# A change to a kernel

A Trainium2 kernel in raw Bass. Each change is traced through the code before it is run; then its result is given, and at the end why.

## The inputs

From the reference program:

~~~python
kernel_name = 'mk_gps_d1_gnn_r8_a03f8e'
~~~

The reference program's inputs, by name, type and shape:

~~~text
x: float32 [6250, 256]
src: int32 [106250]
dst: int32 [106250]
L0_gnn_W: float32 [256, 256]
L0_gnn_a_src: float32 [8, 32]
L0_gnn_a_dst: float32 [8, 32]
L0_mix_Wqkv: float32 [1536, 256]
L0_mix_Wout: float32 [256, 512]
L0_mix_bout: float32 [256]
L0_ffn_gate_w: float32 [256, 16]
L0_ffn_gate_b: float32 [16]
L0_ffn_w1: float32 [16, 256, 512]
L0_ffn_b1: float32 [16, 512]
L0_ffn_w2: float32 [16, 512, 256]
L0_ffn_b2: float32 [16, 256]
L0_ffn_gamma: float32 [256]
L0_ffn_beta: float32 [256]
~~~

## The kernel

This version passes the check below. Parts that the changes do not touch are left out, as marked.

~~~python
from contextlib import ExitStack, contextmanager
import numpy as np
import concourse.bass as bass
from concourse import mybir
P = 128
N, C = 6250, 256
HEADS, HD = 8, 32
MH, MD = 8, 64
INNER = MH * MD
NE = 106250
EXPERTS, FF, TOPK = 16, 512, 2
EPS = 1e-5
TILES = -(-N // P)
# ... lines 14 to 16 left out
UNROLL = 16
ROUNDS = -(-(ETILES + TILES - 1) // UNROLL)
PAIRS = ROUNDS * UNROLL
PCH = -(-PAIRS // P)
ECH = -(-ETILES // P)
NO_NODE = 1 << 20
# ... lines 23 to 33 stand in the diff
XROW = C + 1
F32, I32, U32 = mybir.dt.float32, mybir.dt.int32, mybir.dt.uint32
ALU = mybir.AluOpType
ACT = mybir.ActivationFunctionType
X = mybir.AxisListType.X
class Steps:
    def __init__(self, engine, sem):
        self.engine, self.sem, self.n, self.base = engine, sem, 0, 0
    def done(self, instruction):
        self.go(instruction)
        self.engine.wait_ge(self.sem, self.base + self.n)
    def at(self, base):
        self.base, self.n = base, 0
    def go(self, instruction):
        self.n += 1
        instruction.then_inc(self.sem, 1)
@contextmanager
def by_two(engine, start, end):
    with engine.Fori(start // 2, end // 2) as half:
        yield half * 2
# ... lines 54 to 65 left out
def is_group_last(g):
    return isinstance(g, int) and g == GROUPS - 1
def starts(t0):
    return isinstance(t0, int) and t0 == 0
def spread(ap, n):
    return ap.unsqueeze(2).to_broadcast([ap.shape[0], ap.shape[1], n])
def over(ap, n):
    return ap.unsqueeze(1).to_broadcast([ap.shape[0], n, ap.shape[1]])
def build(nc, x, src, dst, gnn_W, a_src, a_dst, Wqkv, Wout, bout, gate_w, gate_b, w1, b1, w2, b2,
          gamma, beta, out):
    ctx = ExitStack()
    with ctx:
# ... lines 78 to 90 left out
        bank = [ctx.enter_context(nc.psum_tensor(f"bank{i}", [P, 512], F32)) for i in range(8)]
        dve_on = sem("dve_on")
        pool_on = sem("pool_on")
        ident = sb("ident", [P, P])
        iota = sb("iota", [P, P])
        ones = sb("ones", [P, P])
# ... lines 97 to 107 left out
        mixG = sb("mixG", [P, 2, C])
        bout_row = sb("bout_row", [1, C])
# ... lines 110 to 115 left out
        work_f, acc_f = flat(work), flat(acc)
        def layer_stats(dve, steps, tiles=slice(0, TILES)):
# ... lines 118 to 131 left out
        with ExitStack() as stage:
            def tmp(name, shape, dt=F32):
                return stage.enter_context(nc.sbuf_tensor(name, shape, dt))
# ... lines 135 to 174 left out
            with nc.Block() as block:
                @block.sync
                def _(sp):
# ... lines 178 to 185 left out
                    for q, rows in enumerate((src_rows, dst_rows)):
                        sp.dma_start(rows[ETILES - 1:ETILES, :], last_rows[0:1, q, :]).then_inc(tail_out, 16)
# ... lines 188 to 201 left out
                def _(act):
# ... lines 203 to 206 left out
                    act.dma_start(bout_row[:, :], bout.rearrange("(a c) -> a c", a=1)).then_inc(w_in, 16)
                    for q, a in enumerate((a_src, a_dst)):
                        act.dma_start(a_bc[:, q, :], a.rearrange("h d -> (h d)").partition_broadcast(P)).then_inc(bc_in, 16)
                    for f in range(6):
# ... lines 211 to 213 left out
                        act.copy(to, bank[f][:, :]).then_inc(su_act, 1)
                @block.gpsimd
                def _(pool):
# ... lines 217 to 219 left out
                    pool.sem_inc(padded, 1)
# ... lines 221 to 231 left out
                    pool.sem_inc(consts, 1)
                    pool.memset(acc_f, 0.0).then_inc(su_pool, 1)
                    pool.wait_ge(tk_ready, 1)
                    for c in range(PCH):
                        at = bass.IndirectOffsetOnAxis(ap=tki[:, c:c + 1], axis=0)
                        pool.indirect_dma_start(dst_g[:, c, :], None, dst_rows, at).then_inc(dst_got, 16)
                        pool.indirect_dma_start(src_g[:, c, :], None, src_rows, at).then_inc(src_got, 16)
# ... lines 239 to 241 left out
                def _(pe):
# ... lines 243 to 256 left out
                    pe.matmul(bank[6][:, 0:2 * TILES], ones[:, :], cnt[:, :], start=True, stop=True).then_inc(counts_sum, 1)
# ... lines 258 to 264 left out
                def _(dve):
                    steps = Steps(dve, su_dve)
                    steps.done(dve.memset(ends[:, ECH - 1, :], NO_NODE))
                    dve.sem_inc(padded, 1)
# ... lines 269 to 293 left out
                    dve.sem_inc(tk_ready, 1)
                    steps.done(dve.tensor_scalar(joff[:, :], jk[:, :], float(TILES - 1), float(EXT), ALU.min, ALU.mult))
                    dve.sem_inc(tk_ready, 1)
# ... lines 297 to 315 left out
                    dve.sem_inc(cols_f, 1)
# ... lines 317 to 323 left out
        with ExitStack() as stage:
            def tmp(name, shape, dt=F32):
                return stage.enter_context(nc.sbuf_tensor(name, shape, dt))
# ... lines 327 to 340 left out
            with nc.Block() as block:
# ... lines 342 to 395 left out
                def _(act):
                    act.wait_ge(var_ready, 1)
                    act.activation(rstd[:, :], rstd[:, :], ACT.Sqrt).then_inc(sqrted, 1)
                    def move(t0, b):
# ... lines 400 to 405 left out
                        act.copy(work_f[:, bass.ds(t * EXT, EXT)], bank[2 + b][:, 0:EXT]).then_inc(proj_kept, 1)
                    each_tile(act, move)
        with ExitStack() as stage:
            def tmp(name, shape, dt=F32):
                return stage.enter_context(nc.sbuf_tensor(name, shape, dt))
# ... lines 411 to 422 left out
            with nc.Block() as block:
                @block.vector
                def _(dve):
# ... lines 426 to 433 left out
                    dve.tensor_scalar(diag[:, :], ident[0:2 * HEADS, 0:2 * HEADS], ext1[:, 0:1], None,
                                      ALU.mult).then_inc(diag_ready, 1)
                    dve.wait_ge(amax_ready, 1)
                    steps.done(dve.tensor_copy(amax[:, :], bank[1][:, 0:2 * HEADS]))
                    dve.tensor_tensor(wexp[:, :, :], alpha, over(amax[:, 0:HEADS], TILES), ALU.subtract).then_inc(wexp_in, 1)
# ... lines 439 to 441 left out
                    with dve.Fori(0, TILES) as t:
                        rows = work_f[:, bass.ds(t * EXT, C)].rearrange("p (h d) -> p h d", d=HD)
                        dve.tensor_tensor(rows, rows, spread(wexp_f[:, bass.ds(t * HEADS, HEADS)], HD),
                                          ALU.mult).then_inc(rows_ready, 1)
                @block.tensor
                def _(pe):
                    pe.wait_ge(ext_ready, 1)
                    pe.transpose(bank[0][0:2 * HEADS, 0:P], ext2[:, :], ident[:, :]).then_inc(ext_turned, 1)
# ... lines 450 to 465 left out
        with ExitStack() as stage:
            def tmp(name, shape, dt=F32):
                return stage.enter_context(nc.sbuf_tensor(name, shape, dt))
# ... lines 469 to 497 left out
            with nc.Block() as block:
                @block.gpsimd
                def _(pool):
                    def gathers(r):
                        for s in range(UNROLL):
# ... lines 503 to 505 left out
                            pool.sem_inc(pool_on, 1)
# ... lines 507 to 512 left out
                def _(act):
# ... lines 514 to 518 left out
                    def keys_values(r):
# ... lines 520 to 523 left out
                        act.copy(v_n[:, :], VB[:, :]).then_inc(v_moved, 1)
# ... lines 525 to 532 left out
                def _(sp):
                    def load(r):
                        sp.dma_start(kv_x[:, :], xnT_d[bass.ds(r, 1), :, :].rearrange("a p c -> p (a c)")).then_inc(kvx_in, 16)
# ... lines 536 to 540 left out
                def _(pe):
                    pe.sem_inc(rows_used, UNROLL)
                    pe.sem_inc(summed, 4)
                    pe.sem_inc(k_ready, 1)
# ... lines 545 to 589 left out
                def _(dve):
                    dve.memset(zeros[:, :], 0.0).then_inc(zeros_set, 1)
                    dve.memset(dotsS[:, :, :], 0.0).then_inc(zeros_set, 1)
                    regs = [dve.alloc_register(f"at{s}") for s in range(UNROLL)]
# ... lines 594 to 597 left out
                    def add(k, s):
                        at = dve.snap(regs[s], min_val=0, max_val=(TILES - 1) * EXT)
# ... lines 600 to 604 left out
                    def kv_var_of(r):
                        dve.wait_ge(squared, r + 1)
                        steps.done(dve.tensor_reduce(kv_var[:, :], squares[:, :].rearrange("p (g d) -> p g d", d=MD), X, ALU.add))
                        dve.tensor_scalar(kv_var[:, :], kv_var[:, :], 1.0 / MD, EPS, ALU.mult, ALU.add).then_inc(var_in, 1)
                    def scale_k(r):
# ... lines 610 to 613 left out
                        dve.tensor_tensor(k_n[:, :].rearrange("p (g d) -> p g d", d=MD),
                                          KB[:, :].rearrange("p (g d) -> p g d", d=MD), spread(k_scale[:, :], MD),
                                          ALU.mult).then_inc(k_ready, 1)
# ... lines 617 to 643 left out
                    dve.tensor_copy(mixG[:, :, :].rearrange("p a c -> p (a c)"), bank[7][:, :]).then_inc(g_moved, 1)
# ... lines 645 to 647 left out
        with ExitStack() as stage2:
# ... lines 649 to 655 left out
            with ExitStack() as stage:
                def tmp(name, shape, dt=F32):
                    return stage.enter_context(nc.sbuf_tensor(name, shape, dt))
# ... lines 659 to 662 left out
                x_t = part_of_big(G * C, "p (i c) -> p i c", i=G)
                xnT_t = part_of_big(G * C, "p (i c) -> p i c", i=G)
                stage_x = part_of_big(G * 2 * XROW, "p (i q c) -> p i q c", i=G, q=2)
                gate = tmp("gate", [P, 2, EXPERTS])
                gate_b_row = tmp("gate_b_row", [1, EXPERTS])
                b1_raw = tmp("b1_raw", [EXPERTS * FC, P])
                rsum = tmp("rsum", [P, TILES, HEADS])
                gat = tmp("gat", [P, 2, C])
                stat = tmp("stat", [P, G, 6])
                mv = tmp("mv", [P, G, 2])
                rs = tmp("rs", [P, G])
                row2 = tmp("row2", [P, G, C])
                row2T = tmp("row2T", [P, 2, C])
                logits = tmp("logits", [P, G, EXPERTS])
                top8 = tmp("top8", [P, G, 8])
                top8i = tmp("top8i", [P, G, 8], U32)
                topf = tmp("topf", [P, 2, G])
                gap = tmp("gap", [P, G])
                duo = tmp("duo", [P, 2, G])
# ... lines 682 to 692 left out
                x_got = [sem(f"x_got{i}") for i in range(G)]
                jn_dve, ch_dve = sem("jn_dve"), sem("ch_dve")
                b1_turned, b1_kept = sem("b1_turned"), sem("b1_kept")
                preset = sem("preset")
                mixed = sem("mixed")
                x1_ready = sem("x1_ready")
                var2_ready, sqrt2 = sem("var2_ready"), sem("sqrt2")
                row2_ready, row2_turned, row2T_ready = sem("row2_ready"), sem("row2_turned"), sem("row2T_ready")
                gated, logits_read = sem("gated"), sem("logits_read")
# ... lines 702 to 704 left out
                meta_ready, staged = sem("meta_ready"), sem("staged")
                sent = [sem(f"sent{i}") for i in range(G)]
                def before(i):
                    return 1 if i == 0 else 2
                with nc.Block() as block:
                    @block.sync
                    def _(sp):
                        sp.dma_start(gate[:, :, :], gate_w.rearrange("(c p) e -> p c e", p=P)).then_inc(js_in, 16)
                        sp.dma_start(gate_b_row[:, :], gate_b.rearrange("(a c) -> a c", a=1)).then_inc(js_in, 16)
# ... lines 714 to 716 left out
                        def load(g):
                            for i in range(G):
                                t = g * G + i
                                if not starts(g):
                                    sp.wait_ge(x1_ready, t - G + 3)
                                if is_group_last(g) and i == G - 1:
                                    sp.dma_start(x_t[0:LAST, i, :], x[t * P:N, :]).then_inc(x_got[i], 16)
                                else:
                                    sp.dma_start(x_t[:, i, :], x[bass.ds(t * P, P), :]).then_inc(x_got[i], 16)
                                sp.dma_start(xnT_t[:, i, :], xnT_d[bass.ds(t, 1), :, :].rearrange("a p c -> p (a c)")).then_inc(x_got[i], 16)
                        load(0)
                        with sp.Fori(1, GROUPS - 1) as g:
                            load(g)
                        load(GROUPS - 1)
                        sp.wait_ge(js_in, 80)
# ... lines 732 to 794 stand in the diff
                        pool.iota(node[:, :], pattern=[[1, 1]], base=0, channel_multiplier=1, **kw)
                        pool.iota(carry[:, :], pattern=[[REGION, EXPERTS]], base=0, channel_multiplier=0, **kw)
                        pool.memset(both[:, G, :], 0.0)
                        pool.iota(dest[:, :, :], pattern=[[2 * P, G], [1, 2]], base=0, channel_multiplier=2, **kw).then_inc(preset, 1)
                        def send(g):
                            pool.wait_ge(meta_ready, g + 1)
                            for i in range(G):
                                pool.wait_ge(staged, g * G + i + 1)
                                pool.sem_inc(pool_on, 1)
                                for q in range(2):
                                    pool.indirect_dma_start(slots_x, bass.IndirectOffsetOnAxis(ap=slot[:, q, i:i + 1], axis=0),
                                                            stage_x[:, i, q, :], None, bounds_check=SLOTS - 1,
                                                            oob_is_err=False).then_inc(sent[i], 16)
                        with pool.Fori(0, GROUPS) as g:
                            send(g)
                        for i in range(G):
                            pool.wait_ge(sent[i], 32 * GROUPS)
                    @block.vector
                    def _(dve):
                        steps = Steps(dve, jn_dve)
                        steps.done(dve.tensor_scalar(rsum[:, :, :], acc[:, :, C:C + HEADS], 1e-16, None, ALU.add))
                        steps.done(dve.reciprocal(rsum[:, :, :], rsum[:, :, :]))
                        dve.wait_ge(preset, 1)
                        steps.done(dve.tensor_scalar(valid[:, :], node[:, :], float(LAST), None, ALU.is_lt))
# ... lines 819 to 866 stand in the diff
                                chosen.go(dve.tensor_tensor(one[:, q, :, :], over(iota[:, 0:EXPERTS], G), spread(topf[:, q, :], EXPERTS), ALU.is_equal))
                            dve.wait_ge(ch_dve, chosen.base + chosen.n)
                            if last_group:
                                for q in range(2):
                                    dve.tensor_scalar(one[:, q, G - 1, :], one[:, q, G - 1, :], valid[:, 0:1], None, ALU.mult).then_inc(masked, 1)
                                dve.wait_ge(masked, 2)
                            chosen.done(dve.tensor_tensor(both[:, 0:G, :], one[:, 0, :, :], one[:, 1, :, :], ALU.add))
                            dve.sem_inc(both_ready, 1)
# ... lines 875 to 888 left out
                            chosen.done(dve.tensor_tensor(carry[:, :], carry[:, :], bank[6][:, G * EXPERTS:P], ALU.add))
                            for q in range(2):
                                chosen.done(dve.tensor_tensor(hit[:, :, :], place[:, :, :], one[:, q, :, :], ALU.mult))
                                chosen.done(dve.tensor_reduce(slot_f[:, q, :], hit[:, :, :], X, ALU.add))
                            if last_group:
                                for q in range(2):
                                    dve.tensor_tensor(slot_f[:, q, G - 1:G], slot_f[:, q, G - 1:G], beyond[:, :], ALU.add).then_inc(masked, 1)
                                dve.wait_ge(masked, 4)
                            chosen.done(dve.tensor_copy(slot[:, :, :], slot_f[:, :, :]))
# ... lines 898 to 910 stand in the diff
            plan = keep_("plan", [1, STILES, 4], I32)
            with ExitStack() as stage:
                def tmp(name, shape, dt=F32):
                    return stage.enter_context(nc.sbuf_tensor(name, shape, dt))
                fill = tmp("fill", [P, XROW])
                fill_at = tmp("fill_at", [1, EXPERTS], I32)
# ... lines 917 to 931 left out
                with nc.Block() as block:
                    @block.gpsimd
                    def _(pool):
# ... lines 935 to 938 left out
                        pool.iota(region0[:, :], pattern=[[REGION, EXPERTS]], base=0, channel_multiplier=0, **kw).then_inc(rt_set, 1)
                    @block.sync
                    def _(sp):
                        regs = [sp.alloc_register(f"fill{e}") for e in range(EXPERTS)]
                        sp.wait_ge(fill_set, 1)
                        sp.dma_start(slots_x[NULL_ROW:SLOTS, :], fill[:, :]).then_inc(filled, 16)
                        sp.wait_ge(fill_at_set, 1)
                        sp.load(regs, fill_at[0:1, :])
                        for e in range(EXPERTS):
                            at = sp.snap(regs[e], min_val=0, max_val=NULL_ROW - P)
                            sp.dma_start(slots_x[bass.ds(at, P), :], fill[:, :]).then_inc(filled, 16)
# ... lines 950 to 955 left out
                    def _(dve):
                        steps = Steps(dve, rt_dve)
                        steps.done(dve.tensor_copy(fill_at[:, :], carry[0:1, :]))
                        dve.sem_inc(fill_at_set, 1)
# ... lines 960 to 979 left out
                        steps.done(dve.tensor_tensor(srow[:, :], srow[:, :], real[:, :], ALU.mult))
                        steps.done(dve.tensor_scalar(plan[:, :, 0], srow[:, :], float(NULL_ROW), None, ALU.add))
                        steps.done(dve.memset(plan[:, :, 3], 0))
            with ExitStack() as stage:
                def tmp(name, shape, dt=F32):
                    return stage.enter_context(nc.sbuf_tensor(name, shape, dt))
                w1_s = big[:, 0:2048].rearrange("p (b c f) -> p b c f", b=2, c=2)
                w2_s = big[:, 2048:4096].rearrange("p (b c f) -> p b c f", b=2, c=4)
                hid = big[:, 4096:5120].rearrange("p (b f s) -> p b f s", b=2, f=4)
# ... lines 989 to 995 stand in the diff
                in_turned, inT_ready = sem("in_turned"), sem("inT_ready")
                h_done, h_ready = sem("h_done"), sem("h_ready")
                y_done, y_ready = sem("y_done"), sem("y_ready")
                y_out = [sem(f"y_out{b}") for b in range(2)]
                x1_shifted = sem("x1_shifted")
                with nc.Block() as block:
                    @block.sync
                    def _(sp):
                        regs = [sp.alloc_register(f"plan_sp{q}") for q in range(3)]
                        def load(s0, b):
                            s = s0 + b
                            sp.load(regs, plan[0:1, bass.ds(s, 1), 0:3].rearrange("p a q -> p (a q)"))
                            r = sp.snap(regs[0], min_val=0, max_val=NULL_ROW)
                            e = sp.snap(regs[1], min_val=0, max_val=EXPERTS - 1)
                            other = sp.snap(regs[2], min_val=0, max_val=1)
                            sp.wait_ge(inT_ready, s + 1)
                            sp.dma_start(in_s[:, b, :], slots_x[bass.ds(r, P), :]).then_inc(in_got[b], 16)
                            sp.wait_ge(h_done, s + 1)
                            sp.dma_start(w1_s[:, b, :, :], w1[bass.ds(e, 1), :, :].rearrange("a (c p) f -> p (a c) f", p=P),
                                         cond=other).then_inc(w1_got[b], 16)
                            sp.wait_ge(y_done, s + 1)
                            sp.dma_start(w2_s[:, b, :, :], w2[bass.ds(e, 1), :, :].rearrange("a (c p) f -> p (a c) f", p=P),
                                         cond=other).then_inc(w2_got[b], 16)
                        with by_two(sp, 0, STILES) as s0:
                            load(s0, 0)
                            load(s0, 1)
                    @block.tensor
                    def _(pe):
                        pe.sem_inc(inT_ready, 2)
                        pe.sem_inc(h_done, 2)
                        pe.sem_inc(y_done, 2)
                        pe.sem_inc(y_ready, 2)
                        def turn(s, b, got):
                            pe.wait_ge(in_got[b], got)
                            for c in range(2):
                                m = pe.transpose(bank[b][:, c * P:(c + 1) * P], in_s[:, b, c * P:(c + 1) * P], ident[:, :])
                            m.then_inc(in_turned, 1)
                        def hidden(s, b, got):
                            pe.wait_ge(inT_ready, s + 3)
                            pe.wait_ge(w1_got[b], got)
                            for f in range(FC):
                                for c in range(2):
                                    m = pe.matmul(bank[2 + b][:, f * P:(f + 1) * P], w1_s[:, b, c, f * P:(f + 1) * P],
                                                  inT[:, b, c * P:(c + 1) * P], start=c == 0, stop=c == 1)
                            m.then_inc(h_done, 1)
                        def down(s, b, got):
                            pe.wait_ge(h_ready, s + 1)
                            pe.wait_ge(w2_got[b], got)
                            pe.wait_ge(y_ready, s + 1)
                            for f in range(FC):
# ... lines 1046 to 1064 stand in the diff
                        down(STILES - 1, 1, 8 * STILES)
                    @block.scalar
                    def _(act):
                        e_reg = act.alloc_register("expert_act")
                        def relu(s0, b):
                            s = s0 + b
                            act.load(e_reg, plan[0:1, bass.ds(s, 1), 1:2].rearrange("p a q -> p (a q)"))
                            e = act.snap(e_reg, min_val=0, max_val=EXPERTS - 1)
# ... lines 1073 to 1082 left out
                    def _(dve):
                        e_reg = dve.alloc_register("expert_dve")
                        def move_in(s, b, m):
                            dve.wait_ge(in_turned, s + 1)
                            dve.wait_ge(h_done, s + 1)
                            dve.tensor_copy(goal[:, m, :], in_s[:, b, C:XROW])
                            dve.tensor_copy(inT[:, b, :], bank[b][:, 0:C]).then_inc(inT_ready, 1)
                        def move_out(s, b, m):
                            dve.load(e_reg, plan[0:1, bass.ds(s, 1), 1:2].rearrange("p a q -> p (a q)"))
                            e = dve.snap(e_reg, min_val=0, max_val=EXPERTS - 1)
                            dve.wait_ge(y_done, s + 3)
# ... lines 1094 to 1108 stand in the diff
                    def _(pool):
                        def send(s, b, m):
                            pool.wait_ge(y_ready, s + 3)
                            pool.sem_inc(pool_on, 1)
                            pool.indirect_dma_start(moe_d, bass.IndirectOffsetOnAxis(ap=goal[:, m, :], axis=0), res[:, b, :], None,
                                                    bounds_check=2 * TILES * P - 1, oob_is_err=False).then_inc(y_out[b], 16)
                        def shift_x1(t):
# ... lines 1116 to 1129 stand in the diff
                        for b in range(2):
                            pool.wait_ge(y_out[b], 8 * STILES)
            with ExitStack() as stage:
                y_got = big[:, 0:2 * G * 2 * C].rearrange("p (b i q c) -> p b i q c", b=2, i=G, q=2)
# ... lines 1134 to 1141 left out
                with nc.Block() as block:
                    @block.sync
                    def _(sp):
                        def load(g):
                            full = G - 1 if g == GROUPS - 1 else G
                            sp.wait_ge(y_used, g + 1)
                            sp.dma_start(y_got[:, g % 2, 0:full, :, :].rearrange("p i q c -> p i (q c)"),
                                         moe_t[g * G:g * G + full, :, :, :].rearrange("t p q c -> p t (q c)")).then_inc(y_in[g % 2], 16)
                            if full < G:
                                sp.dma_start(y_got[0:LAST, g % 2, full, :, :], moe_t[TILES - 1, 0:LAST, :, :]).then_inc(y_in[g % 2], 16)
# ... lines 1152 to 1163 left out
                        sp.wait_ge(o_out, 16 * (GROUPS + 1))
                    @block.scalar
                    def _(act):
                        with act.Fori(0, GROUPS) as g:
# ... lines 1168 to 1171 left out
                            for i in range(G):
                                rows = work_f[:, bass.ds((g * G + i) * EXT, C)]
# ... lines 1174 to 1176 left out
                    def _(pool):
                        with pool.Fori(0, GROUPS) as g:
                            for i in range(G):
                                rows = work_f[:, bass.ds((g * G + i) * EXT, C)]
                                pool.wait_ge(scaled, g * G + i + 1)
                                pool.tensor_tensor(rows, rows, gamma_bc[:, :], ALU.mult).then_inc(stretched, 1)
                    @block.vector
                    def _(dve):
# ... lines 1185 to 1187 left out
                        dve.sem_inc(y_used, 2)
                        def sums(g, b):
                            steps.at(g * STEPS)
                            dve.wait_ge(y_in[b], 8 * (g - b) + 16 + (16 if is_group_last(g) else 0))
                            for q in range(2):
                                for i in range(G):
                                    rows = work_f[:, bass.ds((g * G + i) * EXT, C)]
                                    steps.go(dve.scalar_tensor_tensor(rows, y_got[:, b, i, q, :], share_f[:, bass.ds(g * G + i + q * TILES, 1)],
                                                                      rows, ALU.mult, ALU.add))
                                dve.wait_ge(cb_dve, steps.base + steps.n)
                            dve.sem_inc(y_used, 1)
# ... lines 1199 to 1202 left out
                            dve.wait_ge(cb_dve, steps.base + steps.n)
                            layer_stats(dve, steps, bass.ds(g * G, G))
                            dve.sem_inc(var3_ready, 1)
                            group_rstd, group_mean = rstd[:, bass.ds(g * G, G)], mean[:, bass.ds(g * G, G)]
                            dve.wait_ge(sqrt3, g + 1)
                            dve.sem_inc(dve_on, 1)
                            steps.done(dve.reciprocal(group_rstd, group_rstd))
                            steps.done(dve.scalar_tensor_tensor(group_mean, group_mean, -1.0, group_rstd, ALU.mult, ALU.mult))
                            dve.sem_inc(var3_ready, 1)
                            assert steps.n == STEPS, steps.n
                        def final(g):
                            for i in range(G):
                                t = g * G + i
                                rows = work_f[:, bass.ds(t * EXT, C)]
                                dve.wait_ge(stretched, t + 1)
                                dve.tensor_tensor(rows, rows, acc_f[:, bass.ds(t * EXT, C)], ALU.add).then_inc(o_ready, 1)
# ... lines 1219 to 1245 left out
~~~

## The check

Each version is built for the chip and then run in the instruction-level simulator with its race detector on. The run must end, and the outputs must be finite and agree with the reference within bounds. A version can fail by a data race, a semaphore race, a deadlock, NaN or inf, wrong values, a read of memory that it has not written, or a refusal by the build. The simulator fills memory that was never written with NaN and refuses most reads of bytes that still belong to an earlier tile. The race detector takes semaphore waits and drains, with what follows from them, as order. Queue order serves between TensorE's matmuls and transposes, except in the row-tile case below; on another engine it does not order a compute instruction's write after an earlier compute instruction's read, whatever the distance. It also counts as data races, when nothing orders them, two engines on one PSUM bank and 32-partition quadrant, reads included; two matmuls from different row tiles of one tiling mode into one bank and quadrant; and two Pool instructions in which different Q7 cores both read or both write the same 16 partitions, the cores being counted from each operand's start partition. A wait on an engine's compute instruction covers its earlier compute instructions. Most reads of SBUF or PSUM bytes last written under another tensor's name are refused, padding included.

## Change 1, to the kernel above

~~~diff
--- before.py
+++ after.py
@@ -23,11 +23,11 @@
 EXT = C + 2 * HEADS
 ROW = C + HEADS
 STILES = (N * TOPK + EXPERTS * (P - 1)) // P
-STILES += -(STILES - 2) % 4
+STILES += -(STILES - 2) % 8
 FC = FF // P
 G = 7
 GROUPS = TILES // G
-assert GROUPS * G == TILES and (STILES - 2) % 4 == 0
+assert GROUPS * G == TILES and (TILES - 1) % 4 == 0
 REGION = (TILES + 1) * P
 NULL_ROW = EXPERTS * REGION
 SLOTS = NULL_ROW + P
@@ -732,63 +732,84 @@
                     @block.tensor
                     def _(pe):
                         pe.sem_inc(x1_ready, 2)
-                        pe.sem_inc(logits_read, 2)
+                        pe.sem_inc(logits_read, 1)
                         pe.sem_inc(row2T_ready, 2)
                         pe.wait_ge(js_in, 80)
                         pe.transpose(bank[7][:, 0:EXPERTS * FC], b1_raw[:, :], ident[0:EXPERTS * FC, 0:EXPERTS * FC]).then_inc(b1_turned, 1)
-                        def mix(g):
-                            for i in range(G):
-                                t, b = g * G + i, i % 2
-                                pe.wait_ge(x_got[i], 32 * g + 32)
-                                pe.wait_ge(x1_ready, t + 3 - before(i))
-                                for c in range(2):
-                                    pe.matmul(bank[b][:, 0:C], xnT_t[:, i, c * P:(c + 1) * P], mixG[:, c, :], start=c == 0, stop=False)
-                                pe.matmul(bank[b][:, 0:C], ones[0:1, :], bout_row[:, :], start=False, stop=False)
-                                pe.matmul(bank[b][:, 0:C], ident[:, :], x_t[:, i, :], start=False, stop=True).then_inc(mixed, 1)
-                        def gates(g):
-                            for i in range(G):
-                                t, b = g * G + i, i % 2
-                                pe.wait_ge(row2_ready, t + 1)
-                                pe.wait_ge(logits_read, t + 3 - before(i))
-                                for c in range(2):
-                                    m = pe.transpose(bank[2 + b][:, c * P:(c + 1) * P], row2[:, i, c * P:(c + 1) * P], ident[:, :])
-                                m.then_inc(row2_turned, 1)
-                                pe.wait_ge(row2T_ready, t + 3)
-                                for c in range(2):
-                                    pe.matmul(bank[4 + b][:, 0:EXPERTS], row2T[:, b, c * P:(c + 1) * P], gate[:, c, :], start=c == 0, stop=False)
-                                pe.matmul(bank[4 + b][:, 0:EXPERTS], ones[0:1, :], gate_b_row[:, :], start=False, stop=True).then_inc(gated, 1)
+                        def mix(g, i):
+                            t, b = g * G + i, i % 2
+                            pe.wait_ge(x_got[i], 32 * g + 32)
+                            pe.wait_ge(x1_ready, t + 3 - before(i))
+                            for c in range(2):
+                                pe.matmul(bank[b][:, 0:C], xnT_t[:, i, c * P:(c + 1) * P], mixG[:, c, :], start=c == 0, stop=False)
+                            pe.matmul(bank[b][:, 0:C], ones[0:1, :], bout_row[:, :], start=False, stop=False)
+                            pe.matmul(bank[b][:, 0:C], ident[:, :], x_t[:, i, :], start=False, stop=True).then_inc(mixed, 1)
+                        def turn(g, i):
+                            t, b = g * G + i, i % 2
+                            pe.wait_ge(row2_ready, t + 1)
+                            pe.wait_ge(row2T_ready, t + 3 - before(i))
+                            for c in range(2):
+                                m = pe.transpose(bank[2 + b][:, c * P:(c + 1) * P], row2[:, i, c * P:(c + 1) * P], ident[:, :])
+                            m.then_inc(row2_turned, 1)
+                        def gates(g, i):
+                            t, b = g * G + i, i % 2
+                            out_ = bank[4][:, i * EXPERTS:(i + 1) * EXPERTS]
+                            if i == 0:
+                                pe.wait_ge(logits_read, g + 1)
+                            pe.wait_ge(row2T_ready, t + 3)
+                            for c in range(2):
+                                pe.matmul(out_, row2T[:, b, c * P:(c + 1) * P], gate[:, c, :], start=c == 0, stop=False)
+                            pe.matmul(out_, ones[0:1, :], gate_b_row[:, :], start=False, stop=True).then_inc(gated, 1)
+                        def rank(g):
                             pe.wait_ge(both_ready, g + 1)
                             pe.matmul(bank[6][:, 0:P], below[:, :], both[:, :, :].rearrange("p i e -> p (i e)"), start=True, stop=False)
                             for i in range(G):
                                 m = pe.matmul(bank[6][:, (i + 1) * EXPERTS:P].rearrange("p (i e) -> p i e", e=EXPERTS), ones[:, :],
                                               over(both[:, i, :], G - i), start=False, stop=i == G - 1)
                             m.then_inc(ranked, 1)
-                        mix(0)
-                        with pe.Fori(1, GROUPS) as g:
-                            mix(g)
-                            gates(g - 1)
-                        gates(GROUPS - 1)
+                        def group(g, more):
+                            for i in range(G):
+                                turn(g, i)
+                                if more:
+                                    mix(g + 1, i)
+                                if i > 0:
+                                    gates(g, i - 1)
+                            gates(g, G - 1)
+                            rank(g)
+                        for i in range(G):
+                            mix(0, i)
+                        with pe.Fori(0, GROUPS - 1) as g:
+                            group(g, True)
+                        group(GROUPS - 1, False)
                     @block.scalar
                     def _(act):
                         act.wait_ge(b1_turned, 1)
                         act.copy(b1T[:, :], bank[7][:, 0:EXPERTS * FC]).then_inc(b1_kept, 1)
-                        def put(g):
+                        def root(g):
                             act.wait_ge(var2_ready, g + 1)
                             act.activation(rs[:, :], rs[:, :], ACT.Sqrt).then_inc(sqrt2, 1)
-                            for i in range(G):
-                                t, b = g * G + i, i % 2
-                                act.wait_ge(row2_turned, t + 1)
-                                act.copy(row2T[:, b, :], bank[2 + b][:, 0:C]).then_inc(row2T_ready, 1)
+                        def stage_(g, places):
+                            for i in places:
                                 if not starts(g):
                                     act.wait_ge(sent[i], 32 * g)
                                 for q in range(2):
                                     act.copy(stage_x[:, i, q, 0:C], row2[:, i, :])
-                                act.copy(work_f[:, bass.ds(t * EXT, C)], row2[:, i, :]).then_inc(staged, 1)
+                                act.copy(work_f[:, bass.ds((g * G + i) * EXT, C)], row2[:, i, :]).then_inc(staged, 1)
+                        def group(g, more):
+                            for i in range(G):
+                                act.wait_ge(row2_turned, g * G + i + 1)
+                                act.copy(row2T[:, i % 2, :], bank[2 + i % 2][:, 0:C]).then_inc(row2T_ready, 1)
+                            if more:
+                                root(g + 1)
+                            stage_(g, range(G // 2 + 1))
                             act.wait_ge(e_in, g + 1)
                             act.activation(gap[:, :], gap[:, :], ACT.Exp).then_inc(e_out, 1)
-                        put(0)
-                        with act.Fori(1, GROUPS) as g:
-                            put(g)
+                            stage_(g, range(G // 2 + 1, G))
+                        root(0)
+                        group(0, True)
+                        with act.Fori(1, GROUPS - 1) as g:
+                            group(g, True)
+                        group(GROUPS - 1, False)
                     @block.gpsimd
                     def _(pool):
                         kw = dict(allow_small_or_imprecise_dtypes=True)
@@ -819,48 +840,69 @@
                         steps.done(dve.tensor_scalar(beyond[:, :], node[:, :], float(LAST), float(SLOTS), ALU.is_ge, ALU.mult))
                         rsum_f = rsum[:, :, :].rearrange("p t h -> p (t h)")
                         first = steps.n
-                        def joined(g):
-                            steps.at(first + g * 2 * G)
+                        def sweep(g, join):
+                            if join is not None:
+                                steps.at(first + join * 2 * G)
+                            if g is not None and not starts(g):
+                                dve.wait_ge(staged, g * G)
                             for i in range(G):
-                                t, b = g * G + i, i % 2
-                                rows = acc_f[:, bass.ds(t * EXT, C)]
-                                steps.done(dve.tensor_tensor(gat[:, b, :].rearrange("p (h d) -> p h d", d=HD),
-                                                             rows.rearrange("p (h d) -> p h d", d=HD),
-                                                             spread(rsum_f[:, bass.ds(t * HEADS, HEADS)], HD), ALU.mult))
-                                dve.wait_ge(mixed, t + 1)
-                                steps.done(dve.tensor_tensor(rows, gat[:, b, :], bank[b][:, 0:C], ALU.add))
-                                dve.sem_inc(x1_ready, 1)
+                                if join is not None:
+                                    t, b = join * G + i, i % 2
+                                    rows = acc_f[:, bass.ds(t * EXT, C)]
+                                    steps.go(dve.tensor_tensor(gat[:, b, :].rearrange("p (h d) -> p h d", d=HD),
+                                                               rows.rearrange("p (h d) -> p h d", d=HD),
+                                                               spread(rsum_f[:, bass.ds(t * HEADS, HEADS)], HD), ALU.mult))
+                                if g is not None:
+                                    dve.tensor_scalar(row2[:, i, :], acc_f[:, bass.ds((g * G + i) * EXT, C)], mv[:, i, 0:1],
+                                                      rs[:, i:i + 1], ALU.subtract, ALU.mult).then_inc(row2_ready, 1)
+                                if join is not None:
+                                    if i > 0:
+                                        stats_of(join, i - 1)
+                                        dve.wait_ge(jn_dve, steps.base + 2 * i + 1)
+                                    else:
+                                        dve.wait_ge(jn_dve, steps.base + 1)
+                                    dve.wait_ge(mixed, t + 1)
+                                    dve.tensor_tensor(rows, gat[:, b, :], bank[b][:, 0:C], ALU.add).then_inc(x1_ready, 1)
+                            if join is not None:
+                                stats_of(join, G - 1)
+                        def stats_of(g, i):
+                            t = g * G + i
+                            dve.wait_ge(x1_ready, t + 3)
+                            dve.sem_inc(dve_on, 1)
+                            steps.go(dve.bn_stats(stat[:, i, :], acc_f[:, bass.ds(t * EXT, C)]))
                         chosen = Steps(dve, ch_dve)
-                        CHOICE = 6 * G + 23
-                        def choose(g):
-                            chosen.at(g * CHOICE)
-                            last_group = is_group_last(g)
-                            for i in range(G):
-                                chosen.go(dve.bn_stats(stat[:, i, :], acc_f[:, bass.ds((g * G + i) * EXT, C)]))
-                            dve.wait_ge(ch_dve, chosen.base + chosen.n)
+                        SPREAD, CHOICE = G + 1, 2 * G + 22
+                        def spread_of(g):
+                            if starts(g):
+                                chosen.at(0)
+                            else:
+                                chosen.at(g * (SPREAD + 1) + (g - 1) * CHOICE)
+                            dve.wait_ge(jn_dve, first + (g + 1) * 2 * G)
                             dve.sem_inc(dve_on, 1)
                             for i in range(G):
                                 chosen.go(dve.bn_aggr(mv[:, i, :], stat[:, i, :]))
                             dve.wait_ge(ch_dve, chosen.base + chosen.n)
                             chosen.done(dve.tensor_scalar(rs[:, :], mv[:, :, 1], EPS, None, ALU.add))
                             dve.sem_inc(var2_ready, 1)
+                        def invert(g):
                             dve.wait_ge(sqrt2, g + 1)
+                            dve.sem_inc(dve_on, 1)
                             chosen.done(dve.reciprocal(rs[:, :], rs[:, :]))
-                            if not starts(g):
-                                dve.wait_ge(staged, g * G)
+                        def choose(g):
+                            last_group = is_group_last(g)
+                            chosen.at((GROUPS if last_group else g + 2) * (SPREAD + 1) + g * CHOICE - (0 if last_group else 1))
+                            dve.wait_ge(gated, (g + 1) * G)
+                            chosen.done(dve.tensor_copy(logits[:, :, :].rearrange("p i e -> p (i e)"), bank[4][:, 0:G * EXPERTS]))
+                            dve.sem_inc(logits_read, 1)
                             for i in range(G):
-                                dve.tensor_scalar(row2[:, i, :], acc_f[:, bass.ds((g * G + i) * EXT, C)], mv[:, i, 0:1],
-                                                  rs[:, i:i + 1], ALU.subtract, ALU.mult).then_inc(row2_ready, 1)
+                                chosen.go(dve.max(top8[:, i, :], logits[:, i, :]))
+                            dve.wait_ge(ch_dve, chosen.base + chosen.n)
+                            dve.sem_inc(dve_on, 1)
                             for i in range(G):
-                                dve.wait_ge(gated, g * G + i + 1)
-                                chosen.done(dve.tensor_copy(logits[:, i, :], bank[4 + i % 2][:, 0:EXPERTS]))
-                                dve.sem_inc(logits_read, 1)
-                                chosen.done(dve.max(top8[:, i, :], logits[:, i, :]))
-                                chosen.go(dve.tensor_copy(duo[:, :, i], top8[:, i, 0:2]))
                                 chosen.go(dve.max_index(top8i[:, i, :], top8[:, i, :], logits[:, i, :]))
+                            chosen.go(dve.tensor_copy(duo[:, :, :], top8[:, :, 0:2].rearrange("p i q -> p q i")))
                             dve.wait_ge(ch_dve, chosen.base + chosen.n)
-                            chosen.go(dve.tensor_copy(topf[:, 0, :], top8i[:, :, 0]))
-                            chosen.go(dve.tensor_copy(topf[:, 1, :], top8i[:, :, 1]))
+                            chosen.go(dve.tensor_copy(topf[:, :, :], top8i[:, :, 0:2].rearrange("p i q -> p q i")))
                             chosen.done(dve.tensor_tensor(gap[:, :], duo[:, 1, :], duo[:, 0, :], ALU.subtract))
                             dve.sem_inc(e_in, 1)
                             for q in range(2):
@@ -898,13 +940,20 @@
                             chosen.done(dve.tensor_scalar(dest[:, :, :], dest[:, :, :], float(2 * P * G), None, ALU.add))
                             dve.sem_inc(meta_ready, 1)
                             assert chosen.n == CHOICE, chosen.n
+                            chosen.at(chosen.base + CHOICE)
                         share_f = share[:, :, :].rearrange("p q t -> p (q t)")
-                        joined(0)
-                        joined(1)
-                        choose(0)
-                        with dve.Fori(2, GROUPS) as g:
-                            joined(g)
-                            choose(g - 1)
+                        sweep(None, 0)
+                        spread_of(0)
+                        invert(0)
+                        def group(g):
+                            sweep(g, g + 1)
+                            spread_of(g + 1)
+                            choose(g)
+                            invert(g + 1)
+                        group(0)
+                        with dve.Fori(1, GROUPS - 1) as g:
+                            group(g)
+                        sweep(GROUPS - 1, None)
                         choose(GROUPS - 1)
                         dve.wait_ge(b1_kept, 1)
             b2_bc = keep_("b2_bc", [P, EXPERTS * C])
@@ -989,7 +1038,7 @@
                 in_s = big[:, 5120:5120 + 2 * XROW].rearrange("p (b c) -> p b c", b=2)
                 inT = big[:, 5636:6148].rearrange("p (b c) -> p b c", b=2)
                 res = big[:, 6148:6660].rearrange("p (b c) -> p b c", b=2)
-                goal = tmp("goal", [P, 4, 1], I32)
+                goal = tmp("goal", [P, 8, 1], I32)
                 w1_got = [sem(f"w1_got{b}") for b in range(2)]
                 w2_got = [sem(f"w2_got{b}") for b in range(2)]
                 in_got = [sem(f"in_got{b}") for b in range(2)]
@@ -1046,19 +1095,21 @@
                                 m = pe.matmul(bank[4 + b][:, 0:C], hid[:, b, f, :], w2_s[:, b, f, :], start=f == 0, stop=f == FC - 1)
                             m.then_inc(y_done, 1)
                         turn(0, 0, 16)
+                        turn(1, 1, 16)
                         hidden(0, 0, 16)
-                        turn(1, 1, 16)
+                        turn(2, 0, 32)
                         hidden(1, 1, 16)
+                        turn(3, 1, 32)
                         down(0, 0, 16)
-                        turn(2, 0, 32)
                         def two(s, more):
                             hidden(s, 0, 8 * s + 16)
-                            down(s - 1, 1, 8 * s)
-                            turn(s + 1, 1, 8 * s + 16)
-                            hidden(s + 1, 1, 8 * s + 16)
-                            down(s, 0, 8 * s + 16)
                             if more:
                                 turn(s + 2, 0, 8 * s + 32)
+                            down(s - 1, 1, 8 * s)
+                            hidden(s + 1, 1, 8 * s + 16)
+                            if more:
+                                turn(s + 3, 1, 8 * s + 32)
+                            down(s, 0, 8 * s + 16)
                         with by_two(pe, 2, STILES - 2) as s:
                             two(s, True)
                         two(STILES - 2, False)
@@ -1094,15 +1145,15 @@
                             if not (isinstance(s, int) and s < 2):
                                 dve.wait_ge(y_out[b], 8 * (s - b))
                             dve.tensor_tensor(res[:, b, :], bank[4 + b][:, 0:C], b2_bc[:, bass.ds(e * C, C)], ALU.add).then_inc(y_ready, 1)
-                        def four(s):
-                            for i in range(4):
+                        def eight(s):
+                            for i in range(8):
+                                move_in(s + i + 2, i % 2, (i + 2) % 8)
                                 move_out(s + i, i % 2, i)
-                                move_in(s + i + 2, i % 2, (i + 2) % 4)
                         move_in(0, 0, 0)
                         move_in(1, 1, 1)
-                        four(0)
-                        with dve.Fori(1, (STILES - 2) // 4) as h:
-                            four(h * 4)
+                        eight(0)
+                        with dve.Fori(1, (STILES - 2) // 8) as h:
+                            eight(h * 8)
                         move_out(STILES - 2, 0, 0)
                         move_out(STILES - 1, 1, 1)
                     @block.gpsimd
@@ -1116,14 +1167,14 @@
                             rows = acc_f[:, bass.ds(t * EXT, C)]
                             pool.tensor_tensor(rows, rows, beta_bc[:, :], ALU.add).then_inc(x1_shifted, 1)
                         shift_x1(TILES - 1)
-                        with pool.Fori(0, (TILES - 1) // 2) as h:
-                            for i in range(4):
-                                send(h * 4 + i, i % 2, i)
+                        with pool.Fori(0, (TILES - 1) // 4) as h:
+                            for i in range(8):
+                                send(h * 8 + i, i % 2, i)
                                 if i % 2 == 0:
-                                    shift_x1(h * 2 + i // 2)
-                        with pool.Fori((TILES - 1) // 2, (STILES - 2) // 4) as h:
-                            for i in range(4):
-                                send(h * 4 + i, i % 2, i)
+                                    shift_x1(h * 4 + i // 2)
+                        with pool.Fori((TILES - 1) // 4, (STILES - 2) // 8) as h:
+                            for i in range(8):
+                                send(h * 8 + i, i % 2, i)
                         send(STILES - 2, 0, 0)
                         send(STILES - 1, 1, 1)
                         pool.wait_ge(x1_shifted, TILES)
~~~

### Trace

1. The hunks, in order.
- Constants: `STILES` is padded modulo 8, and the assert now tests `(TILES - 1) % 4`.
- PE, join block: `mix`, `turn`, `gates` and `rank` are interleaved. Logits go to `bank[4]` columns `i*16`. `logits_read` is preset to 1 and counted per group. `turn` waits on `row2T_ready`.
- ACT: split into `root`, `stage_` and `group`. Touches `rs`, `row2T`, `stage_x`, `gap`, `staged`.
- DVE: `sweep`, `stats_of`, `spread_of`, `invert`, `choose`. Touches `jn_dve`, `ch_dve`, `x1_ready`, `stat`, `mv`, `rs`, `row2`.
- DVE order, plus `chosen.at(chosen.base + CHOICE)`.
- `goal` grows to 8 slots.
- Expert block: PE turns run two tiles ahead, DVE puts `move_in` before `move_out` in eights, Pool loops in eights.

2. Constants. TILES = 49 and GROUPS = 7. (12500 + 2032) // 128 = 113. -(111) % 8 = 1 gives STILES = 114, the same as before. 48 % 4 = 0, so the assert holds.

3. `ch_dve` counts. Old per-tile part: G bn_stats, G bn_aggr, 1 add, 1 reciprocal, 4G in the gate loop, 2 `topf` copies and 1 `gap`, which is 6G + 5. That leaves 18 for the untouched tail. The new `choose` has 1 + G + G + 1 + 1 + 1 + 18 = 2G + 22 = 36 = CHOICE. `spread_of` issues 8 and `invert` 1.
- spread_of(0) ends at 8, invert(0) at 9.
- spread_of(1) has base 9 + 0 = 9 and ends at 17.
- choose(0) has base 2·9 − 1 = 17 and ends at 53. invert(1) ends at 54.
- spread_of(2) has base 18 + 36 = 54. choose(1) has base 27 + 36 − 1 = 62.
- choose(5) has base 63 + 180 − 1 = 242 and ends at 278. invert(6) ends at 279. choose(6) has base 63 + 216 = 279.

Every base matches the running count.

4. `jn_dve` and `gat`. A sweep issues mult0, mult1, stats0, mult2, stats1, and so on to stats6, 14 in all. For i > 0, mult_i is number 2i and stats(i−1) is number 2i + 1, so `steps.base + 2 * i + 1` covers both. mult_i rewrites the `gat[:, b]` that add(i−2) read. Trip i−1 ran `stats_of(join, i - 2)` with `wait_ge(x1_ready, t + 3)`, which is that add. At a group edge `stats_of(join, G - 1)` waits for add6. bn_stats(g+1) overwrites `stat` after spread_of(g) waited on `ch_dve` for its bn_aggr reads.

5. Are `mv` and `rs` rewritten while the `row2` ops of sweep(g) still read them? Each `row2` op for place i precedes add_i on DVE, and stats6 follows the last of them. spread_of(g+1) waits `jn_dve ≥ first + (g+2)·14`, and that wait covers earlier DVE instructions. `root(g+1)` follows `var2_ready`, and `invert` waits on `sqrt2` and uses `done`. This path is ordered.

6. `row2`, `row2T` and banks 2/3.
- DVE rewrites `row2` after `staged ≥ g*G`. ACT's stage copies follow all seven `row2_turned` waits, so PE's reads are covered too.
- turn(t) waits `row2T_ready ≥ t + 1` (copy t−2 done). At i = 0 it waits t + 2 (copy t−1, also b = 0).
- ACT overwrites `row2T[:, b]` on `row2_turned ≥ t+1`. On PE, gates(i−2) is issued before turn(i), and matmuls complete in program order. At i = 0 the whole earlier group precedes.

7. `bank[4]`. Each tile opens its group with `start=c == 0` and finishes it before the next tile begins. The Trainium skill, PSUM — Partial Sum Buffer, says that flag clears bits and not data, so finished columns survive. DVE reads 112 columns after `gated ≥ (g+1)*G`. gates(g+1, 0) waits `logits_read ≥ g + 2`, which is the preset 1 plus choose(g)'s completed copy.

8. Is there a cycle in the join block?
- PE runs turn(g,i) then mix(g+1,i). DVE issues `row2_i` before it waits on `mixed`. SP's load needs only `x1_ready` of the previous group.
- ACT `root(g+1)` needs spread_of(g+1), which comes before choose(g). Its Exp wait comes after that.
- `stage_(g)` waits `sent[i] ≥ 32g`, which needs choose(g−1) and stage(g−1), both earlier.
- The `sent` waits for places 4 to 6 now come after `e_out`. Previously the Exp followed all seven `sent` waits, and that ordered choose(g)'s rewrite of `slot` after send(g−1)'s offset reads. The lines holding DVE's `e_out` and `sent` waits (875 to 888) are left out, so this cannot be settled.

9. Expert block, PE and SP. The new order is turn0, turn1, hidden0, turn2, hidden1, turn3, down0, then hidden2, turn4, down1, hidden3, turn5, down2.
- turn(s+2) writes `bank[b]` after hidden(s) waited `inT_ready ≥ s + 3`, which is move_in(s) done.
- turn2 needs SP load(2): `inT_ready ≥ 3`, after load(1), whose `y_done ≥ 2` is met by the preset.
- turn3 needs the input DMA of load(3). That follows load(2)'s w2 wait, `y_done ≥ 3`, which is down(0).
- down0 is issued after turn3 on PE.

10. That cycle, with the quoted lines. In `load`, s = 2: `sp.wait_ge(y_done, s + 1)` is `y_done ≥ 3`. The preset is `pe.sem_inc(y_done, 2)`, and each `down` adds 1, so 3 needs down(0). The wait is unconditional, since `cond=other` sits only on the DMA. SP runs `load(s0, 0)` then `load(s0, 1)` in order, so load(3)'s `dma_start(in_s[:, 1, :], ...)` cannot issue before down(0) ends. PE's `turn(3, 1, 32)` begins with `pe.wait_ge(in_got[1], 32)`. `in_got[1]` has 16 from load(1), and the second 16 comes only from load(3). PE therefore stops at turn3 with down(0) behind it, while SP stops in load(2). Only `down` increments `y_done`. In the old order down(0) came before turn(2), so the wait was met. The SP block is untouched by the diff.

11. The remaining places.
- DVE finishes move_in(2), which needs `h_done ≥ 3`, and then blocks in move_out(0) on `y_done ≥ 3`.
- Pool slots agree with DVE: tile s uses s % 8, and 112 and 113 map to 0 and 1. `shift_x1` covers 0 to 47 plus 48.
- Before the hang, `goal` slots 0 to 2 are each written once, with no reuse.

12. Weighing. The SP/PE cycle of step 10 is certain on every schedule and rests only on printed lines. It occurs at tile 3 of the expert block. The one thing that could come earlier is a race on `slot` in the join block (step 8), which depends on lines left out and is only possible. The forecast is a deadlock: PE waiting for `in_got[1] ≥ 32` and SP waiting for `y_done ≥ 3`.

Verdict before the run: it deadlocks (chance of passing: 2 in 100).

### Result

The version deadlocked.

~~~text
DeadlockException: Deadlock detected!
simulate(): machine quiescent with 9 timeline(s) still parked — deadlock:
  Core 0: PE waits for SP, SP waits for PE.
  The program has branches, so an instruction said to be still to come may never run.
  Core 0: PE is stuck at I-3591 (Matmult, kernel.py:1080): in_got1 (Sem226) is 16 and must be >= 32. SP I-3538 (DMACopy, kernel.py:1061) adds 16 on each pass of its loop, and SP is stuck in that loop at I-3517.
  Core 0: SP is stuck at I-3517 (DMACopy, kernel.py:1066): y_done (Sem231) is 2 and must be >= 3. PE I-3599 (Matmult, kernel.py:1095) would add 1, but comes 6 instructions after I-3591, where PE is stuck; 5 more instructions would add to it.
  Core 0: PL is stuck at I-4205 (EventSemaphore, just before kernel.py:1164): y_ready (Sem232) is 2 and must be >= 3. DVE I-3821 (TensorTensor, kernel.py:1147) would add 1, but comes 1 instruction after I-5727, where DVE is stuck; 17 more instructions would add to it.
  Core 0: ACT is stuck at I-3726 (RegisterAlu, just before kernel.py:1127): h_done (Sem229) is 4 and must be >= 5. PE I-3622 (Matmult, kernel.py:1087) would add 1, but comes 18 instructions after I-3591, where PE is stuck; 3 more instructions would add to it.
  Core 0: DVE is stuck at I-5727 (FusedRegOps, just before kernel.py:1147): y_done (Sem231) is 2 and must be >= 3. PE I-3599 (Matmult, kernel.py:1095) would add 1, but comes 6 instructions after I-3591, where PE is stuck; 5 more instructions would add to it.
~~~

## Trying a fix

Step 10 found it: PE wants `in_got1` at 32, has 16; SP wants `y_done` at 3, has 2. In `two`, `turn(s + 2, ...)` and `turn(s + 3, ...)` likewise precede the `down` that SP needs first. Each turn must follow it; reordering PE keeps SP's buffer waits.

~~~diff
--- before.py
+++ after.py
@@ -1100,15 +1100,15 @@
                         turn(2, 0, 32)
                         hidden(1, 1, 16)
+                        down(0, 0, 16)
                         turn(3, 1, 32)
-                        down(0, 0, 16)
                         def two(s, more):
                             hidden(s, 0, 8 * s + 16)
+                            down(s - 1, 1, 8 * s)
                             if more:
                                 turn(s + 2, 0, 8 * s + 32)
-                            down(s - 1, 1, 8 * s)
                             hidden(s + 1, 1, 8 * s + 16)
+                            down(s, 0, 8 * s + 16)
                             if more:
                                 turn(s + 3, 1, 8 * s + 32)
-                            down(s, 0, 8 * s + 16)
                         with by_two(pe, 2, STILES - 2) as s:
                             two(s, True)
~~~

Every `turn(t)` from tile 3 on now follows `down(t - 3)`, which lets SP leave `load(t - 1)` and fetch tile t. Tile t is still turned before `hidden(t - 1)`, and each semaphore target keeps its value. The eight `goal` slots cover the reuse distance. The remaining risk is a fault that the deadlock hid. Chance of passing: 77 in 100.

The patched version passed the check.

The run confirms that with this PE order the program ends in the simulator, with no race reported and with values within bounds; it was not run on a chip. The patch cures the cycle and gives up a turn's place ahead of `down(t - 3)`. The cause's "Each turn must follow it" holds only while `load` keeps its `y_done` wait ahead of the next `in_s` DMA; splitting `load` is another place to mend. The forecast's `slot` doubt guessed at left-out lines; no race appeared.

## Why change 1 failed

The rule comes from the code: on a queue that issues in order, a load cannot pass a wait whose increment its own consumer issues behind its wait for that load. Before the change `turn(t)` came after `down(t - 2)`, so SP could always reach the next `in_s` DMA.

A chip would hang too (not run): the Trainium skill, DMA: Bandwidth & Descriptors, says a DMA's semaphore wait happens on the issuing sequencer before dispatch.

The trace in hindsight. Steps 9 and 10 decided it, and both hold: step 9 followed the new PE order to the conflict, and step 10 showed that no line could release either side. Step 11's stop of DVE in move_out(0) also holds.

Step 8 rested on left-out lines and guessed that they hold DVE's waits. Its doubt about a race on `slot` is settled for the checker only: the patched version keeps the same join block and passed.

To carry over. When a change makes a consumer engine run further ahead, as with turns issued before an earlier tile's last matmul, replay the unchanged producer queue in its issue order. Check that no wait ahead of the load that is now needed earlier needs an increment that the consumer now issues behind its own wait for that load.
